# A change to a kernel

A Trainium2 kernel in raw Bass. Each change is traced through the code before it is run; then its result is given, and at the end why.

## The inputs

From the reference program:

~~~python
kernel_name = 'mk_conv_attn_hybrid_d2_conv_nchw256_r4_436eb7'
~~~

The reference program's inputs, by name, type and shape:

~~~text
x: float32 [16, 64, 16, 16]
L0_conv_W1: float32 [64, 64]
L0_conv_b1: float32 [64]
L0_conv_Wl: float32 [9, 256, 128]
L0_conv_bl: float32 [9, 128]
L0_conv_Wr: float32 [9, 256, 128]
L0_conv_Wf: float32 [128, 256]
L0_conv_bf: float32 [256]
L0_conv_W2: float32 [64, 64]
L0_conv_b2: float32 [64]
L1_attn_W_in: float32 [64, 256]
L1_attn_b_in: float32 [256]
L1_attn_W_conv: float32 [128, 128]
L1_attn_b_conv: float32 [128]
L1_attn_A_log: float32 [128, 16]
L1_attn_W_bc: float32 [128, 32]
L1_attn_b_bc: float32 [32]
L1_attn_W_dt: float32 [128, 128]
L1_attn_b_dt: float32 [128]
L1_attn_W_out: float32 [128, 64]
L1_attn_b_out: float32 [64]
L1_ffn_Wr: float32 [64, 8]
L1_ffn_br: float32 [8]
L1_ffn_ln_g: float32 [8, 64]
L1_ffn_ln_b: float32 [8, 64]
L1_ffn_W1: float32 [8, 64, 256]
L1_ffn_b1: float32 [8, 256]
L1_ffn_W2: float32 [8, 256, 64]
L1_ffn_b2: float32 [8, 64]
~~~

## The kernel

This version passes the check below. Parts that the changes do not touch are left out, as marked.

~~~python
import concourse.bass as bass
from concourse import mybir
from contextlib import ExitStack
B, D, HW = 16, 64, 256
HALF = B // 2
G = HALF
T = 2 * HW
HID, NODES, NE = 128, 64, 9
NODE = {"A": (0, 32), "B": (32, 48), "C": (48, 64)}
EDGES = [("A", "B"), ("B", "A"), ("A", "C"), ("C", "A"), ("B", "C"), ("C", "B"), ("A", "A"), ("B", "B"), ("C", "C")]
INNER, ST = 128, 16
BLK = INNER // ST
NBLK = INNER // BLK
SLOTS = NBLK // 2
CHUNKS = 4
# ... lines 16 to 21 stand in the diff
for _name, _n in (("b1", EXP * KC), ("bl", NE), ("b_in", 2), ("b_conv", 1), ("b_dt", 1),
                  ("b_out", 1), ("b2", EXP), ("cb2", 1), ("ln_g", EXP), ("ln_b", EXP)):
    R[_name] = _at
# ... lines 25 to 31 stand in the diff
prep1 cols_ev wmt_ev a_exp a_neg a_selx prep2 wz bz b1c wbr ffn_g ffn_h ffn_l
cen1 sq1 var1 ln1 rs1 xn1 z_mm g_mm xc sg
dtz_mm b_mm c_rep_mm sp_abs sp_exp sp_ln sp_relu cs dt u dt_out u_out dt_in0 dt_in1 dhi dlo dt_pe u_in0 u_in1 u_in2 u_in3 col0 aexp
bm scan cm ysum
yg po t1 cen2 sq2 var2 ln2 rs2 lnq rq tn xn2 xh2 xl2
lg lgb m1 dd ex s1 ms1 o1 e2 m2 s2 s2r ms2 o2 den rden num wt wn wtr wtc wt_out wb0 wb1 wb2
f1 gl f2 me acc out_sem""".split()
def rep(ap, axis, n):
    v = ap.unsqueeze(axis)
    return v.broadcast_to([*v.shape[:axis], n, *v.shape[axis + 1:]])
def build(nc, x, cW1, cb1, Wl, bl, Wr, Wf, bf, cW2, cb2, W_in, b_in, W_conv, b_conv, A_log, W_bc, b_bc,
          W_dt, b_dt, W_out, b_out, fWr, fbr, ln_g, ln_b, W1, b1, W2, b2, out):
# ... lines 44 to 46 left out
    AX = mybir.AxisListType.X
    dt_dram = nc.dram_tensor("dt_scratch", (2, BLK, NBLK, T), fp32, kind="Internal").ap()
    u_dram = nc.dram_tensor("u_scratch", (2, BLK, NBLK, T), fp32, kind="Internal").ap()
    w_dram = nc.dram_tensor("w_scratch", (2, 2 * EXP, HW), fp32, kind="Internal").ap()
    ctx = ExitStack()
    with ctx:
        def sb(name, shape, dt=fp32):
            return ctx.enter_context(nc.sbuf_tensor(name, shape, dt))
        S = {n: ctx.enter_context(nc.semaphore(n)) for n in SEMS}
        def since(eng, name, count):
            if count <= 0:
                return
            eng.wait_ge(S[name], count)
        def so_far(g, ahead):
            return min(g + ahead, G)
# ... lines 62 to 72 left out
        ident = sb("ident", [128, 128])
# ... lines 74 to 76 left out
        gsel = sb("gsel", [128, NBLK])
# ... lines 78 to 85 left out
        cols = sb("cols", [128, NROWS])
# ... lines 87 to 95 left out
        Aneg = sb("Aneg", [128, NBLK])
        Aexp = sb("Aexp", [128, NBLK])
# ... lines 98 to 105 left out
        W2s = sb("W2s", [128, EXP, KC, D])
        b1c = sb("b1c", [128, EXP * KC])
# ... lines 108 to 117 left out
        av = sb("av", [128, NBLK, T])
        ub = sb("ub", [128, NBLK, T])
        RING = 8
        hs = sb("hs", [128, RING, 2, T])
        ygs = sb("ygs", [128, T])
        t1 = sb("t1s", [128, 2, HW])
        sq2 = sb("sq2s", [128, HW])
        rs2 = sb("rs2s", [128, HW])
        rqs = sb("rqs", [128, HW])
# ... lines 127 to 132 stand in the diff
        wbs = sb("wbs", [128, EXP, HW])
        hb = sb("hb", [128, 4, T])
        mes = sb("mes", [128, 4, HW])
        acc = sb("accs", [128, 2, HW])
        def within(buf, at, shape):
            n = 1
            for d in shape:
                n *= d
            names = "abcd"[:len(shape)]
            view = buf[:, at:at + n]
            if len(shape) > 1:
                view = view.rearrange("p (" + " ".join(names) + ") -> p " + " ".join(names), **dict(zip(names[1:], shape[1:])))
            return view, at + n
        gn = hs[:, :, :, :].rearrange("p a b t -> p (a b t)")[:, 0:HALF * HW].rearrange("p (b f) -> p b f", b=HALF)
        buf0 = av[:, :, :].rearrange("p m t -> p (m t)")
        buf1 = ub[:, :, :].rearrange("p m t -> p (m t)")
        sel0 = hs[:, RING - 1, :, :].rearrange("p a t -> p (a t)")[:, 0:4 * 128].rearrange("p (m n) -> p m n", m=4)
        B0 = hs[:, RING - 2, 0, :]
        W1g = wbs[:, :, :]
        W1r = hb[:, :, :].rearrange("p r t -> p (r t)").rearrange("p (e f) -> p e f", e=EXP)
        Wrs_raw, at = within(buf0, 0, [NE, 2, HID])
        Wls, at = within(buf0, at, [NE, 2, HID])
# ... lines 155 to 160 stand in the diff
        Asel, at = within(buf1, at, [ST, BLK])
        cb1s, at = within(buf1, at, [NODES])
        cW1bd, at = within(buf1, at, [2 * NODES])
        rows, at = within(buf1[0:NROWS], at, [128])
        assert at <= NBLK * T
        P = ctx.enter_context(nc.psum_tensor("P", [128, 8, 512], fp32))
        BB = 2
        XD, XA, XB, XC, YS = 3, 4, 5, 6, 7
        v = nc.vector
        a_ = nc.scalar
        pe = nc.tensor
        gp = nc.gpsimd
        chances = P[:, XC, 64:64 + 4 * EXP].rearrange("p (c e) -> p c e", e=EXP)
        def gbank(g):
            return XC if g < 2 else XB
# ... lines 176 to 201 left out
                    sp_.wait_ge(S["dt_out"], 16 * (g + 1))
                if 4 * c not in BY_PE:
                    sp_.dma_start(av[:, 4 * c:4 * c + 4, :], rep(dt_dram[p][:, 4 * c:4 * c + 4, :], 0, ST)).then_inc(S[f"dt_in{c}"], 16)
                if c == (g == 0):
                    sp_.wait_ge(S["u_out"], 16 * (g + 1))
                sp_.dma_start(ub[:, 4 * c:4 * c + 4, :], rep(u_dram[p][:, 4 * c:4 * c + 4, :], 0, ST)).then_inc(S[f"u_in{c}"], 16)
        def sp_weights(sp_, g):
            sp_.wait_ge(S["wt_out"], 16 * (g + 1))
            if g == 0:
                sp_.wait_ge(S["ffn_l"], 1)
            since(sp_, "me", EXP * g)
            for r, (lo, hi) in enumerate(((0, 2), (2, 4), (4, 8))):
                for h in range(2):
                    sp_.dma_start(wbs[64 * h:64 * h + 64, lo:hi, :],
                                  rep(w_dram[g % 2][EXP * h + lo:EXP * h + hi, :], 0, 64)).then_inc(S[f"wb{r}"], 16)
        def sp_out(sp_, g, p):
            sp_.wait_ge(S["acc"], EXP * (g + 1))
            for h in range(2):
                sp_.dma_start(ov[h, :, g:g + 1, :], acc[64 * h:64 * h + 64, p:p + 1, :]).then_inc(S["out_sem"], 16)
        @block.sync
        def _(sp_):
# ... lines 223 to 236 left out
            def row(name, ap, off=0):
                sp_.dma_start(rows[R[name] + off:R[name] + off + ap.shape[0], 0:ap.shape[-1]], ap).then_inc(S["ld_rows"], 16)
            row("b1", b1.rearrange("e (k f) -> (e k) f", f=128))
            row("bl", bl)
            sp_.dma_start(rows[R["b_in"]:R["b_in"] + 1, :], b_in[0:INNER].unsqueeze(0)).then_inc(S["ld_rows"], 16)
            sp_.dma_start(rows[R["b_in"] + 1:R["b_in"] + 2, :].rearrange("p (q c e) -> p q c e", q=4, c=4),
                          b_in[INNER:2 * INNER].rearrange("(c q e) -> q c e", c=4, q=4).unsqueeze(0)).then_inc(S["ld_rows"], 16)
            row("b_conv", b_conv.unsqueeze(0))
            row("b_dt", b_dt.unsqueeze(0))
            sp_.dma_start(bbc[:, :], b_bc.rearrange("(a s) -> a s", a=2)).then_inc(S["ld_rows"], 16)
            for h in range(2):
# ... lines 248 to 253 stand in the diff
            for h in range(2):
                sp_.dma_start(W1r[64 * h:64 * h + 64, :, :], W1.rearrange("e d n -> d e n")).then_inc(S["ld_ffn"], 16)
            sp_.dma_start(W2s[:, :, :, :], W2.rearrange("e (k p) d -> p e k d", p=128)).then_inc(S["ld_dup"], 16)
            for h in range(2):
                sp_.dma_start(Wrt[64 * h:64 * h + 64, h, :], fWr).then_inc(S["ld_dup"], 16)
            sp_.dma_start(brs[:, :], rep(fbr, 0, 128)).then_inc(S["ld_dup"], 16)
            for g in range(2):
# ... lines 261 to 269 left out
        def step_input(eng, by, g, p):
# ... lines 271 to 274 left out
            by.tensor_tensor(dts[:, p, :], rl[:, :], sp[:, :], ALU.add).then_inc(S["dt"], 1)
            eng.wait_ge(S["dt"], g + 1)
            by.tensor_tensor(u[:, :], dts[:, p, :], xc[:, p, :], ALU.mult).then_inc(S["u"], 1)
        def pool_restart(eng, g, c):
            if 4 * c not in BY_PE:
                since(eng, f"dt_in{c}", loads(c, g))
            gp.memset(av[:, 4 * c:4 * c + 4, :].rearrange("p m (h f) -> p m h f", h=2)[:, :, :, 0:1], 0.0).then_inc(S["col0"], 1)
        def pool_slot(eng, g, p, n):
            eng.wait_ge(S["scan"], SLOTS * g + n + 1)
            if n == 0:
                eng.wait_ge(S["cs"], g + 1)
            at = (SLOTS * g + n) % RING
# ... lines 287 to 293 stand in the diff
            else:
                eng.wait_ge(S["acc"], EXP * g + e)
                prev = acc[:, p, :]
            gp.tensor_tensor(acc[:, p, :], prev, mes[:, e % 4, :], ALU.add).then_inc(S["acc"], 1)
        def pool_dlo(eng, g):
            eng.wait_ge(S["dhi"], g + 1)
            gp.tensor_tensor(D2[0:64, :], dts[64:128, g % 2, :], D2[64:128, :], ALU.subtract).then_inc(S["dlo"], 1)
        def pool_x2(eng, g):
# ... lines 302 to 304 left out
            since(eng, "acc", EXP * g)
            gp.tensor_tensor(X2[64:128, :], xnt2[:, :], X2[0:64, :], ALU.subtract).then_inc(S["xl2"], 1)
        def pool_router(eng, g):
            eng.wait_ge(S["xl2"], g + 1)
            eng.wait_ge(S["o2"], g + 1)
            gp.tensor_tensor(rt[:, 9], rt[:, 8], rep(rv[:, 2], 2, EXP), ALU.mult).then_inc(S["num"], 1)
            eng.wait_ge(S["num"], g + 1)
            gp.tensor_tensor(rt[:, 10], rt[:, 9], rt[:, 4], ALU.add).then_inc(S["wt"], 1)
            eng.wait_ge(S["wt"], g + 1)
            eng.wait_ge(S["rden"], g + 1)
            since(eng, "wtr", 2 * g)
            gp.tensor_tensor(rt[:, 11], rt[:, 10], rep(rv[:, 5], 2, EXP), ALU.mult).then_inc(S["wn"], 1)
        @block.gpsimd
        def _(eng):
            gp.memset(cW1bd[:, :], 0.0).then_inc(S["k_cw1"], 1)
            gp.memset(ident[:, :], 0.0).then_inc(S["k_zero"], 1)
            gp.memset(avg_m[:, :], 0.0).then_inc(S["k_zero"], 1)
            gp.memset(cW2bd[:, :], 0.0).then_inc(S["k_zero"], 1)
            gp.memset(Wrt[:, :, :], 0.0).then_inc(S["k_zero"], 1)
# ... lines 324 to 329 stand in the diff
            for h in range(2):
                gp.memset(avg_m[64 * h:64 * h + 64, 64 * h:64 * h + 64], 1.0 / D).then_inc(S["k_misc"], 1)
            eng.wait_ge(S["k_misc"], 2)
            gp.affine_select(out=ident[:, :], in_=ident[:, :], compare_op=ALU.not_equal, fill=1.0, base=0,
                             pattern=[[-1, 128]], channel_multiplier=1).then_inc(S["k_ident"], 1)
            pv = pair_m[:, :].rearrange("p (a b) -> p a b", b=2)
            gp.affine_select(out=pv, in_=pv, compare_op=ALU.is_ge, fill=0.0, base=0,
                             pattern=[[-2, 64], [0, 2]], channel_multiplier=1).then_inc(S["k_sel"], 1)
            gp.affine_select(out=gsel[:, :], in_=gsel[:, :], compare_op=ALU.is_ge, fill=0.0, base=0,
                             pattern=[[-BLK, NBLK]], channel_multiplier=1).then_inc(S["k_sel"], 1)
            eng.wait_ge(S["k_sel"], 2)
            gp.affine_select(out=pv, in_=pv, compare_op=ALU.is_ge, fill=0.0, base=1,
                             pattern=[[2, 64], [0, 2]], channel_multiplier=-1).then_inc(S["k_sel"], 1)
            gp.affine_select(out=gsel[:, :], in_=gsel[:, :], compare_op=ALU.is_ge, fill=0.0, base=BLK - 1,
                             pattern=[[BLK, NBLK]], channel_multiplier=-1).then_inc(S["k_sel"], 1)
            gp.memset(epst[:, :], EPS).then_inc(S["k_misc"], 1)
            gp.memset(eps2t[:, :], EPS * EPS).then_inc(S["k_misc"], 1)
            gp.memset(onet[:, :], 1.0).then_inc(S["k_misc"], 1)
            for e in range(EXP):
                gp.memset(rank[:, :, e:e + 1], float(EXP - e)).then_inc(S["k_misc"], 1)
            eng.wait_ge(S["k_ident"], 1)
            gp.tensor_tensor(cen_m[:, :], ident[:, :], avg_m[:, :], ALU.subtract).then_inc(S["k_misc"], 1)
            for k, m in enumerate(BY_PE):
                gp.tensor_tensor(selD[:, k, :].rearrange("p (s e) -> p s e", e=BLK), rep(ident[:, BLK * k:BLK * k + BLK], 1, ST),
                                 rep(ident[:, BLK * m:BLK * m + BLK], 1, ST), ALU.add).then_inc(S["k_seld"], 1)
            for m in range(4):
                gp.tensor_copy(sel0[:, m, :].rearrange("p (s e) -> p s e", e=BLK),
                               rep(ident[:, BLK * m:BLK * m + BLK], 1, ST)).then_inc(S["k_sel0"], 1)
            eng.wait_ge(S["ld_wr"], 32)
            for ti, t in enumerate("ABC"):
                e0, e1, e2 = node_edges(t)
                gp.tensor_tensor(Wrsum[:, ti], Wrs_raw[:, e0], Wrs_raw[:, e1], ALU.add).then_inc(S["wrs_ready"], 1)
            eng.wait_ge(S["wrs_ready"], 3)
            for ti, t in enumerate("ABC"):
                gp.tensor_tensor(Wrsum[:, ti], Wrsum[:, ti], Wrs_raw[:, node_edges(t)[2]], ALU.add).then_inc(S["wrs_ready"], 1)
            eng.wait_ge(S["ld_ffn"], 32)
            eng.wait_ge(S["cols_ev"], 1)
            gp.tensor_tensor(W1g[:, :, :], W1r[:, :, :], rep(cols[:, R["ln_g"]:R["ln_g"] + EXP], 2, FH),
                             ALU.mult).then_inc(S["ffn_g"], 1)
            eng.wait_ge(S["ffn_h"], 1)
            gp.tensor_tensor(W1L[:, :, :], W1g[:, :, :], W1H[:, :, :], ALU.subtract).then_inc(S["ffn_l"], 1)
# ... lines 371 to 376 left out
            def body(i, p, nxt, nxt2, prev):
                q = 1 - p
                def weighted(lo):
                    if prev is not None:
                        for e in range(lo, lo + 2):
# ... lines 382 to 387 left out
                if nxt is not None:
                    step_input(eng, gp, nxt, q)
# ... lines 390 to 399 left out
                if nxt is not None:
                    eng.wait_ge(S["cm"], SLOTS * i + 6)
                    if prev is not None:
                        eng.wait_ge(S["acc"], EXP * prev + 4)
# ... lines 404 to 421 left out
        def act_lnA1(eng, g, bank=XD):
            eng.wait_ge(S["cen1"], g + 1)
            since(eng, "var1", g)
            a_.activation(sq[:, :], P[:, bank, 0:HW], ACT.Square).then_inc(S["sq1"], 1)
        def act_lnA2(eng, g, bank=XD):
            eng.wait_ge(S["var1"], g + 1)
            since(eng, "xn1", g)
            a_.activation(rs[:, :], P[:, bank, HW:T], ACT.Ln, bias=epst[:, 0:1]).then_inc(S["ln1"], 1)
            eng.wait_ge(S["ln1"], g + 1)
            a_.activation(rs[:, :], rs[:, :], ACT.Exp, scale=-0.5).then_inc(S["rs1"], 1)
        def act_siluz(eng, g):
# ... lines 433 to 436 left out
            a_.activation(xc[:, g % 2, :], P[:, XA, :], ACT.Silu, bias=bz[:, 0:1]).then_inc(S["xc"], 1)
        def act_silug(eng, g):
            eng.wait_ge(S["g_mm"], g + 1)
            since(eng, "yg", g - 2)
            a_.activation(sg[:, g % 3, :], P[:, gbank(g), :], ACT.Silu, bias=cols[:, R["b_in"] + 1:R["b_in"] + 2]).then_inc(S["sg"], 1)
        def act_abs(eng, g):
            eng.wait_ge(S["dtz_mm"], g + 1)
            since(eng, "dt", g)
            a_.activation(sp[:, :], P[:, XA, :], ACT.Abs, bias=cols[:, R["b_dt"]:R["b_dt"] + 1]).then_inc(S["sp_abs"], 1)
        def act_softplus(eng, g):
            eng.wait_ge(S["sp_abs"], g + 1)
            a_.activation(sp[:, :], sp[:, :], ACT.Exp, scale=-1.0).then_inc(S["sp_exp"], 1)
            eng.wait_ge(S["sp_exp"], g + 1)
            a_.activation(sp[:, :], sp[:, :], ACT.Ln, bias=onet[:, 0:1]).then_inc(S["sp_ln"], 1)
        def act_c(eng, g, p, bank=XC):
            eng.wait_ge(S["c_rep_mm"], g + 1)
            since(eng, "cm", SLOTS * (g - 1))
            a_.activation(Cs[:, p, :], P[:, bank, :], ACT.Identity, bias=bbcol[:, 1:2]).then_inc(S["cs"], 1)
        def act_dhi(eng, g):
            eng.wait_ge(S["dt"], g + 1)
            since(eng, "dt_pe", len(BY_PE) * g)
            a_.activation(D2[64:128, :], dts[64:128, g % 2, :], ACT.Copy).then_inc(S["dhi"], 1)
        def act_decay(eng, g, *blocks):
            for m in blocks:
                steps = av[:, m, :].rearrange("p (h f) -> p h f", h=2)[:, :, 1:HW]
                if m in BY_PE:
                    eng.wait_ge(S["dt_pe"], len(BY_PE) * g + BY_PE.index(m) + 1)
                    since(eng, "scan", SLOTS * (g - 1) + m // 2 + 1)
                    dt_of = P[:, (YS, XA)[m % 2], :].rearrange("p (h f) -> p h f", h=2)[:, :, 1:HW]
                elif g == 0 and m < 4:
                    eng.wait_ge(S["pdt"], m + 1)
                    dt_of = P[:, (YS, XB)[m % 2], :].rearrange("p (h f) -> p h f", h=2)[:, :, 1:HW]
# ... lines 469 to 472 left out
                a_.activation(steps, dt_of, ACT.Exp, scale=Aneg[:, m:m + 1]).then_inc(S["aexp"], 1)
        def act_lnF1(eng, g):
            eng.wait_ge(S["cen2"], g + 1)
            since(eng, "var2", g)
            a_.activation(sq2[:, :], P[:, XB, 0:HW], ACT.Square).then_inc(S["sq2"], 1)
        def act_rs2(eng, g):
            a_.activation(rs2[:, :], P[:, XB, HW:T], ACT.Ln, bias=epst[:, 0:1]).then_inc(S["ln2"], 1)
        def act_rq(eng, g):
            a_.activation(rqs[:, :], P[:, XB, HW:T], ACT.Ln, scale=1.0 + EPS, bias=eps2t[:, 0:1]).then_inc(S["lnq"], 1)
        def act_rs2_exp(eng, g):
            eng.wait_ge(S["ln2"], g + 1)
            a_.activation(rs2[:, :], rs2[:, :], ACT.Exp, scale=-0.5).then_inc(S["rs2"], 1)
        def act_rq_exp(eng, g):
            eng.wait_ge(S["lnq"], g + 1)
            a_.activation(rqs[:, :], rqs[:, :], ACT.Exp, scale=-0.5).then_inc(S["rq"], 1)
# ... lines 488 to 499 left out
                act_rs2(eng, g)
                act_rq_exp(eng, g)
                act_rs2_exp(eng, g)
        def act_router(eng, g):
            eng.wait_ge(S["dd"], g + 1)
            a_.activation(chances, rt[:, 1], ACT.Exp).then_inc(S["ex"], 1)
# ... lines 506 to 512 stand in the diff
        def act_gelu(eng, g, p):
            for r in (2 * p, 2 * p + 1):
                eng.wait_ge(S["f1"], EXP * KC * g + r + 1)
                since(eng, "f2", EXP * KC * g + max(r - 3, 0))
                a_.activation(hb[:, r % 4, :], P[:, (XA, XB)[r % 2], :], ACT.Gelu, bias=b1c[:, r:r + 1]).then_inc(S["gl"], 1)
        @block.scalar
        def _(eng):
# ... lines 520 to 523 left out
            a_.preload_act_table_set("natural_log_exp_and_others")
            eng.wait_ge(S["k_misc"], 4)
            eng.wait_ge(S["gn_var"], 1)
            a_.activation(gvar[:, :], P[:, 0, 2 * HALF:3 * HALF], ACT.Ln, bias=epst[:, 0:1]).then_inc(S["gn_ln"], 1)
            eng.wait_ge(S["gn_ln"], 1)
            a_.activation(grs[:, :], gvar[:, :], ACT.Exp, scale=-0.5).then_inc(S["gn_rs"], 1)
            eng.wait_ge(S["prep1"], 4)
            eng.wait_ge(S["wmt_ev"], 2)
            a_.activation(Aexp[:, :], P[:, 7, 192:192 + NBLK], ACT.Exp).then_inc(S["a_exp"], 1)
            eng.wait_ge(S["r_add"], 3)
            for b in (0, HALF // 2):
                part = rT[:, :, :].rearrange("p (h b) n -> p h b n", h=2)[:, :, b:b + HALF // 2, :]
                a_.activation(part, part, ACT.Relu, scale=1.0 / 3.0).then_inc(S["r_ready"], 1)
            eng.wait_ge(S["ffn_g"], 1)
            a_.activation(W1H[:, :, :], W1g[:, :, :], ACT.Copy).then_inc(S["ffn_h"], 1)
            def body(i, p, nxt, nxt2, prev):
# ... lines 540 to 562 left out
                if prev is not None:
                    a_.preload_act_table_set("gelu_and_others")
# ... lines 565 to 570 left out
                if nxt2 is not None:
                    a_.preload_act_table_set("silu_and_others")
                    act_siluz(eng, nxt2)
                    act_silug(eng, nxt2)
                a_.preload_act_table_set("natural_log_exp_and_others")
# ... lines 576 to 584 left out
            a_.preload_act_table_set("silu_and_others")
            act_siluz(eng, 0)
            a_.preload_act_table_set("natural_log_exp_and_others")
# ... lines 588 to 590 left out
            a_.activation(B0, P[:, BB, :], ACT.Identity, bias=bbcol[:, 0:1]).then_inc(S["b0"], 1)
# ... lines 592 to 597 left out
            a_.preload_act_table_set("silu_and_others")
# ... lines 599 to 601 left out
            a_.preload_act_table_set("natural_log_exp_and_others")
# ... lines 603 to 610 left out
            a_.preload_act_table_set("gelu_and_others")
# ... lines 612 to 617 left out
        def dve_slot(eng, g, n):
# ... lines 619 to 621 left out
            if g == 0 and n < 2:
                eng.wait_ge(S["pu"], 2 * n + 2)
                eng.wait_ge(S["b0"], 1)
                v.tensor_tensor(ring, ring, rep(B0, 1, 2), ALU.mult).then_inc(S["bm"], 1)
            else:
# ... lines 627 to 629 left out
                v.scalar_tensor_tensor(out=ring, in0=rep(P[:, BB, :], 1, 2), scalar=bbcol[:, 0:1], in1=ub[:, 2 * n:2 * n + 2, :],
                                       op0=ALU.add, op1=ALU.mult).then_inc(S["bm"], 1)
            eng.wait_ge(S["bm"], SLOTS * g + n + 1)
            eng.wait_ge(S["aexp"], NBLK * g + 2 * n + 2)
# ... lines 634 to 636 left out
            v.tensor_tensor_scan(hs[:, (SLOTS * g + n) % RING].rearrange("p a t -> p (a t)"), av[:, 2 * n:2 * n + 2, :].rearrange("p a t -> p (a t)"),
                                 ring.rearrange("p a t -> p (a t)"), 0.0, ALU.mult, ALU.add).then_inc(S["scan"], 1)
        def dve_xn(eng, g, bank=XD):
            eng.wait_ge(S["rs1"], g + 1)
            since(eng, "g_mm", g)
            v.tensor_tensor(xnt[:, :], P[:, bank, 0:HW], rs[:, :], ALU.mult).then_inc(S["xn1"], 1)
        def dve_relu(eng, g):
            bdt = cols[:, R["b_dt"]:R["b_dt"] + 1]
            eng.wait_ge(S["sp_abs"], g + 1)
            since(eng, "u_out", 16 * g)
            if g == 1:
                eng.wait_ge(S["pu"], 4)
            v.tensor_scalar(rl[:, :], P[:, XA, :], bdt, 0.0, ALU.add, ALU.max).then_inc(S["sp_relu"], 1)
        def dve_gate(eng, g):
# ... lines 651 to 653 left out
            v.tensor_tensor(ygs[:, :], P[:, YS, :], sg[:, g % 3, :], ALU.mult).then_inc(S["yg"], 1)
        def dve_t1(eng, g, p):
            eng.wait_ge(S["po"], g + 1)
            v.scalar_tensor_tensor(out=t1[:, p, :], in0=P[:, XC, 0:HW], scalar=cols[:, R["b_out"]:R["b_out"] + 1],
                                   in1=res[:, slice(g * HW, g * HW + HW)], op0=ALU.add, op1=ALU.add).then_inc(S["t1"], 1)
        def dve_lnF(eng, g):
            eng.wait_ge(S["rs2"], g + 1)
            since(eng, "lg", 2 * g)
            v.tensor_tensor(tns[:, :], P[:, XB, 0:HW], rs2[:, :], ALU.mult).then_inc(S["tn"], 1)
        def dve_xn2(eng, g, between=None):
            eng.wait_ge(S["rq"], g + 1)
            since(eng, "xl2", g)
            for h in range(2):
                q = slice(64 * h, 64 * h + 64)
                v.tensor_tensor(xnt2[:, HW * h:HW * h + HW], P[q, XB, 0:HW], rqs[q, :], ALU.mult).then_inc(S["xn2"], 1)
            if between is not None:
                between()
            since(eng, "f1", EXP * KC * g)
            for h in range(2):
                q = slice(64 * h, 64 * h + 64)
                if h == 1 and between is None:
                    dve_router1(eng, g)
                v.tensor_tensor(X2[0:64, HW * h:HW * h + HW], P[q, XB, 0:HW], rqs[q, :], ALU.mult).then_inc(S["xh2"], 1)
        def dve_router1(eng, g):
            logits = P[:, XC, 0:4 * EXP].rearrange("p (c e) -> p c e", e=EXP)
            eng.wait_ge(S["lg"], 2 * (g + 1))
            v.tensor_reduce(rv[:, 0], logits, AX, ALU.max).then_inc(S["m1"], 1)
            eng.wait_ge(S["m1"], g + 1)
            since(eng, "ex", g)
            v.tensor_tensor(rt[:, 1], logits, rep(rv[:, 0], 2, EXP), ALU.subtract).then_inc(S["dd"], 1)
        def dve_router2(eng, g, norm=None):
            bc = lambda k: rep(rv[:, k], 2, EXP)
            ranked = P[:, XC, 128:128 + 4 * EXP].rearrange("p (c e) -> p c e", e=EXP)
            eng.wait_ge(S["ex"], g + 1)
            since(eng, "wn", g)
            v.scalar_tensor_tensor(out=ranked, in0=chances, scalar=1.0, in1=rank[:, :, :], op0=ALU.is_ge, op1=ALU.mult).then_inc(S["s1"], 1)
            eng.wait_ge(S["s1"], g + 1)
            v.tensor_reduce(rv[:, 1], ranked, AX, ALU.max).then_inc(S["ms1"], 1)
            eng.wait_ge(S["ms1"], g + 1)
            v.tensor_tensor(rt[:, 4], ranked, bc(1), ALU.is_equal).then_inc(S["o1"], 1)
            eng.wait_ge(S["o1"], g + 1)
            v.scalar_tensor_tensor(out=rt[:, 5], in0=rt[:, 4], scalar=-2.0, in1=chances, op0=ALU.mult, op1=ALU.add).then_inc(S["e2"], 1)
            eng.wait_ge(S["e2"], g + 1)
            v.tensor_reduce(rv[:, 2], rt[:, 5], AX, ALU.max).then_inc(S["m2"], 1)
# ... lines 698 to 700 left out
            v.tensor_tensor(rt[:, 6], rt[:, 5], bc(2), ALU.is_equal).then_inc(S["s2"], 1)
            v.tensor_scalar(rv[:, 4], rv[:, 2], 1.0, None, ALU.add).then_inc(S["den"], 1)
            eng.wait_ge(S["s2"], g + 1)
            v.tensor_tensor(rt[:, 7], rt[:, 6], rank[:, :, :], ALU.mult).then_inc(S["s2r"], 1)
            eng.wait_ge(S["den"], g + 1)
            v.reciprocal(rv[:, 5], rv[:, 4]).then_inc(S["rden"], 1)
            eng.wait_ge(S["s2r"], g + 1)
            v.tensor_reduce(rv[:, 3], rt[:, 7], AX, ALU.max).then_inc(S["ms2"], 1)
# ... lines 709 to 721 stand in the diff
            for b in range(HALF):
                if b % (HALF // 2) == 0:
                    eng.wait_ge(S["ld_x%d" % (b // (HALF // 2))], 32)
                v.bn_stats(stats[:, b, :], rv3[:, b, :]).then_inc(S["gn_stat"], 1)
            eng.wait_ge(S["gn_stat"], HALF)
            for b in range(HALF):
                v.bn_aggr(mv[:, b, :], stats[:, b, :]).then_inc(S["gn_agg"], 1)
# ... lines 729 to 732 left out
            v.tensor_tensor(gdev[:, 0, :], mv[:, :, 0], gmean[:, :], ALU.subtract).then_inc(S["gn_dev"], 1)
            eng.wait_ge(S["gn_dev"], 2)
            v.tensor_tensor(gdev[:, 0, :], gdev[:, 0, :], gdev[:, 0, :], ALU.mult).then_inc(S["gn_dsq"], 1)
            eng.wait_ge(S["gn_dsq"], 1)
            v.tensor_tensor(gdev[:, 1, :], gdev[:, 0, :], mv[:, :, 1], ALU.add).then_inc(S["gn_dsq"], 1)
            eng.wait_ge(S["gn_rs"], 1)
            for b in range(HALF):
                v.tensor_scalar(gn[:, b, :], rv3[:, b, :], gmean[:, b:b + 1], grs[:, b:b + 1], ALU.subtract, ALU.mult).then_inc(S["gn_out"], 1)
            eng.wait_ge(S["k_ident"], 1)
            v.tensor_reduce(mask8[:, :], ident[:, :].rearrange("p (j e) -> p e j", e=BLK), AX, ALU.add).then_inc(S["k_mask"], 1)
            eng.wait_ge(S["ld_wssm"], 160)
            eng.wait_ge(S["k_mask"], 1)
            v.tensor_tensor(Asel[:, :, :], rep(Als[:, :], 2, BLK), rep(mask8[:, :], 1, ST), ALU.mult).then_inc(S["a_selx"], 1)
            def features(fh):
                for c in range(2):
                    eng.wait_ge(S["ht_mm"], 2 * fh + c + 1)
                    v.tensor_tensor(hT[:, fh].rearrange("p (h b) n -> p b h n", h=2)[:, 4 * c:4 * c + 4],
                                    P[:, 2 * fh + c, :].rearrange("p (b h n) -> p b h n", h=2, n=NODES),
                                    rep(rep(cb1s[:, :], 1, 2), 1, 4), ALU.add).then_inc(S["ht_ev"], 1)
# ... lines 752 to 757 left out
            for ti, t in enumerate("ABC"):
                lo, hi = NODE[t]
                for fh in range(2):
                    v.tensor_reduce(mu[:, ti, fh, :], hT[:, fh, :, lo:hi], AX, ALU.add).then_inc(S["mu_ready"], 1)
            eng.wait_ge(S["mu_ready"], 6)
            for ti, t in enumerate("ABC"):
                lo, hi = NODE[t]
                v.tensor_scalar(mu[:, ti], mu[:, ti], 1.0 / (hi - lo), None, ALU.mult).then_inc(S["mu_ready"], 1)
            eng.wait_ge(S["prep1"], 4)
            v.tensor_copy(bbcol[:, :], P[:, 7, 208:210]).then_inc(S["bbcol"], 1)
            v.tensor_copy(cols[:, :], P[:, 7, 0:NROWS]).then_inc(S["cols_ev"], 1)
# ... lines 769 to 771 left out
            for ti, t in enumerate("ABC"):
                e0, e1, e2 = (R["bl"] + i for i in node_edges(t))
                v.tensor_tensor(blsum[:, ti:ti + 1], cols[:, e0:e0 + 1], cols[:, e1:e1 + 1], ALU.add).then_inc(S["bls_ready"], 1)
            eng.wait_ge(S["bls_ready"], 3)
            for ti, t in enumerate("ABC"):
                e2 = R["bl"] + node_edges(t)[2]
                v.tensor_tensor(blsum[:, ti:ti + 1], blsum[:, ti:ti + 1], cols[:, e2:e2 + 1], ALU.add).then_inc(S["bls_ready"], 1)
# ... lines 779 to 781 left out
            for h in range(2):
                q = slice(64 * h, 64 * h + 64)
# ... lines 784 to 786 left out
            v.tensor_tensor(bz[:, :], P[:, 7, 128:129], cols[:, R["b_conv"]:R["b_conv"] + 1], ALU.add).then_inc(S["bz"], 1)
            eng.wait_ge(S["a_exp"], 1)
            v.tensor_scalar(Aneg[:, :], Aexp[:, :], -1.0, None, ALU.mult).then_inc(S["a_neg"], 1)
            for i in range(2):
                v.tensor_copy(Wrep[:, i], rep(Wbcs[:, ST * i:ST * i + ST], 2, BLK)).then_inc(S["wbr"], 1)
            for ti, t in enumerate("ABC"):
                eng.wait_ge(S["c_mm"], 3)
                v.tensor_scalar(cT[:, ti, :], P[:, 6, B * ti:B * ti + B], blsum[:, ti:ti + 1], None, ALU.add).then_inc(S["c_ev"], 1)
            eng.wait_ge(S["c_ev"], 3)
            eng.wait_ge(S["o_mm"], 3)
            for ti, t in enumerate("ABC"):
                lo, hi = NODE[t]
                n = hi - lo
                bank, at = ((4, 0), (5, 0), (5, B * n))[ti]
                v.tensor_tensor(rT[:, :, lo:hi], P[:, bank, at:at + B * n].rearrange("p (b n) -> p b n", n=n),
                                rep(cT[:, ti, :], 2, n), ALU.add).then_inc(S["r_add"], 1)
            eng.wait_ge(S["k_zero"], 7)
# ... lines 804 to 809 stand in the diff
                eng.wait_ge(S["out_mm"], c + 1)
                v.tensor_tensor(gn[:, 2 * c:2 * c + 2, :], P[:, c, :].rearrange("p (b f) -> p b f", f=HW),
                                rep(bfs[:, :], 1, 2), ALU.add).then_inc(S["out_ev"], 1)
            def residual(c):
                eng.wait_ge(S["y_mm"], c + 1)
                v.scalar_tensor_tensor(out=res[:, 512 * c:512 * c + 512], in0=P[:, MIXED[c], :], scalar=cols[:, R["cb2"]:R["cb2"] + 1],
                                       in1=res[:, 512 * c:512 * c + 512], op0=ALU.add, op1=ALU.add).then_inc(S["res_ready"], 1)
# ... lines 817 to 822 left out
            outputs(3)
            dve_relu(eng, 0)
            step_input(eng, v, 0, 0)
            residual(2)
            residual(3)
            def body(i, p, nxt, nxt2, prev):
                q = 1 - p
# ... lines 830 to 836 stand in the diff
                if prev is not None:
                    dve_gate(eng, prev)
                if i > 0 and nxt is not None:
                    dve_relu(eng, nxt)
                if prev is not None:
                    dve_t1(eng, prev, q)
                dve_slot(eng, i, 1)
# ... lines 844 to 850 left out
                if i == 0:
                    eng.wait_ge(S["prep2"], 3)
                    v.tensor_tensor(b1c[:, :], P[:, XB, 0:EXP * KC], cols[:, R["b1"]:R["b1"] + EXP * KC], ALU.add).then_inc(S["b1c"], 1)
# ... lines 854 to 863 left out
                if nxt is None:
# ... lines 865 to 867 left out
                    v.tensor_tensor(last, last, rep(Cs[:, p, :], 1, 2), ALU.mult).then_inc(S["cm"], 1)
                experts(6)
            for i in range(G):
                body(i, i % 2, i + 1 if i + 1 < G else None, i + 2 if i + 2 < G else None, i - 1 if i > 0 else None)
            dve_gate(eng, G - 1)
            dve_t1(eng, G - 1, 1)
            dve_xn2(eng, G - 1, lambda: dve_lnF(eng, G - 1))
            eng.wait_ge(S["xh2"], 2 * G)
# ... lines 876 to 882 stand in the diff
            if k == 0:
                since(eng, "yg", g)
                eng.wait_ge(S["aexp"], NBLK * g + 15)
            for q in range(4):
                n = 2 * k + q // 2
                last = pe.matmul(P[32 * q:32 * q + 32, YS, :], selS[:, k, :], hs[:, (SLOTS * g + n) % RING, q % 2, :],
# ... lines 889 to 895 stand in the diff
            pe.matmul(P[:, bank, HW:T], avg_m[:, :], sq[:, :], start=True, stop=True).then_inc(S["var1"], 1)
        def pe_projz(eng, g):
            eng.wait_ge(S["xn1"], g + 1)
            since(eng, "sp_relu", g)
            if g == 1:
                eng.wait_ge(S["cs"], 1)
            since(eng, "aexp", NBLK * (g - 1))
            since(eng, "gl", EXP * KC * (g - 2) - 1)
# ... lines 904 to 906 left out
        def pe_projg(eng, g):
# ... lines 908 to 910 left out
            since(eng, "gl", EXP * KC * (g - 2))
# ... lines 912 to 920 left out
            pe.matmul(P[:, BB, :], Wrep[:, 0].rearrange("p s e -> p (s e)"), xc[:, g % 2, :], start=True, stop=True).then_inc(S["b_mm"], 1)
        def pe_c(eng, g, bank=XC):
            if bank == XC:
                eng.wait_ge(S["sg"], g + 1)
            else:
                eng.wait_ge(S["sp_relu"], g + 1)
            since(eng, "t1", g - 1)
# ... lines 928 to 934 stand in the diff
            last.then_inc(S["po"], 1)
        def pe_cenF(eng, g, p):
            eng.wait_ge(S["t1"], g + 1)
            since(eng, "gl", EXP * KC * g)
            pe.matmul(P[:, XB, 0:HW], cen_m[:, :], t1[:, p, :], start=True, stop=True).then_inc(S["cen2"], 1)
        def pe_varF(eng, g):
            eng.wait_ge(S["sq2"], g + 1)
            pe.matmul(P[:, XB, HW:T], avg_m[:, :], sq2[:, :], start=True, stop=True).then_inc(S["var2"], 1)
        def pe_spread(eng, g, m):
# ... lines 944 to 946 left out
            elif m == 9:
                eng.wait_ge(S["sp_relu"], so_far(g, 2))
            else:
                eng.wait_ge(S["aexp"], NBLK * g + m - 1)
            pe.matmul(P[:, (YS, XA)[m % 2], :], selD[:, m - BY_PE[0], :], D2[:, :],
                      start=True, stop=True).then_inc(S["dt_pe"], 1)
        def pe_dt0(eng, m):
            if m >= 2:
                eng.wait_ge(S["aexp"], m - 1)
            pe.matmul(P[:, (YS, XB)[m % 2], :], sel0[:, m, :], dts[:, 0, :], start=True, stop=True).then_inc(S["pdt"], 1)
        def pe_u0(eng, m):
            pe.matmul(P[:, m % 2, :], sel0[:, m, :], u[:, :], start=True, stop=True).then_inc(S["pu"], 1)
        def pe_router(eng, g):
            eng.wait_ge(S["cs"], so_far(g, 3))
            pe.matmul(P[:, XC, 0:4 * EXP], ident[:, :], rep(brs[:, :], 1, 4), start=True, stop=False).then_inc(S["lgb"], 1)
            eng.wait_ge(S["tn"], g + 1)
            for q in range(2):
                pe.matmul(P[:, XC, 2 * EXP * q:2 * EXP * q + 2 * EXP], tns[:, 128 * q:128 * q + 128],
# ... lines 965 to 974 stand in the diff
                eng.wait_ge(S["xl2"], g + 1)
                eng.wait_ge(S["sp_relu"], so_far(g, 2))
                eng.wait_ge(S["aexp"], NBLK * so_far(g, 2))
            if r >= 2:
                eng.wait_ge(S["gl"], EXP * KC * g + r - 1)
            bank = (XA, XB)[r % 2]
            pe.matmul(P[:, bank, :], W1H[:, e, 128 * k:128 * k + 128], X2[:, :], start=True, stop=False)
            pe.matmul(P[:, bank, :], W1L[:, e, 128 * k:128 * k + 128], X2[:, :], start=False, stop=True).then_inc(S["f1"], 1)
        def pe_f2(eng, g, r):
# ... lines 984 to 998 stand in the diff
                pe_f1(eng, g, 2 * p)
                pe_f1(eng, g, 2 * p + 1)
            if p > 0:
                pe_f2(eng, g, 2 * p - 2)
                pe_f2(eng, g, 2 * p - 1)
        def pe_warm(eng, n, bank=YS):
# ... lines 1005 to 1007 left out
        def _(eng):
# ... lines 1009 to 1027 left out
            pe.transpose(P[:, 7, 0:NROWS], rows[:, :], ident[0:NROWS, 0:NROWS]).then_inc(S["prep1"], 1)
            eng.wait_ge(S["ld_wssm"], 160)
            pe.transpose(P[:, 7, 128:192], Wins[0:64, 0:128], ident[0:64, 0:64]).then_inc(S["prep1"], 1)
            eng.wait_ge(S["a_selx"], 1)
            pe.matmul(P[:, 7, 192:192 + NBLK], Asel[:, :, :].rearrange("p s e -> p (s e)"), gsel[:, :], start=True, stop=True).then_inc(S["prep1"], 1)
            eng.wait_ge(S["bbx"], 1)
            pe.transpose(P[:, 7, 208:210], bbx[:, :, :].rearrange("p s e -> p (s e)"), ident[0:2, 0:2]).then_inc(S["prep1"], 1)
            eng.wait_ge(S["wrs_ready"], 6)
            eng.wait_ge(S["ht_ev"], 4)
            for ti, t in enumerate("ABC"):
                lo, hi = NODE[t]
                n = hi - lo
                bank, at = ((4, 0), (5, 0), (5, B * n))[ti]
                for fh in range(2):
                    last = pe.matmul(P[:, bank, at:at + B * n], Wrsum[:, ti, fh, :], hT[:, fh, :, lo:hi], start=(fh == 0), stop=(fh == 1))
# ... lines 1043 to 1046 left out
            pe.matmul(P[:, 7, 128:129], Wcv[:, :], cols[:, R["b_in"]:R["b_in"] + 1], start=True, stop=True).then_inc(S["prep2"], 1)
# ... lines 1048 to 1087 left out
            eng.wait_ge(S["k_sel0"], 4)
# ... lines 1089 to 1107 left out
            eng.wait_ge(S["aexp"], 4)
            eng.wait_ge(S["ld_ffn"], 32)
            for e in range(EXP):
                for k in range(KC):
                    last = pe.matmul(P[:, XB, KC * e + k:KC * e + k + 1], W1r[0:64, e, 128 * k:128 * k + 128],
                                     cols[0:64, R["ln_b"] + e:R["ln_b"] + e + 1], start=True, stop=True)
# ... lines 1114 to 1116 left out
            def body(i, p, nxt, nxt2, prev):
                q = 1 - p
                if prev is not None:
                    pe_po(eng, prev)
                pe_spread(eng, i, 8)
                pe_spread(eng, i, 9)
                if prev is not None:
                    pe_cenF(eng, prev, q)
# ... lines 1125 to 1131 stand in the diff
                if nxt is not None:
                    pe_c(eng, nxt)
                pe_spread(eng, i, 12)
                if nxt2 is not None:
                    pe_cenA(eng, nxt2)
                if prev is not None:
                    pe_router(eng, prev)
# ... lines 1139 to 1160 left out
                    pe_b(eng, nxt)
                if nxt2 is not None:
                    pe_dtz(eng, nxt2)
                for k in range(4):
                    if k == 3 and nxt is None:
                        pe_warm(eng, 10, XB)
                    pe_sum(eng, i, k)
# ... lines 1168 to 1173 stand in the diff
            pe_po(eng, G - 1)
            pe_warm(eng, 2)
            pe_cenF(eng, G - 1, 1)
            pe_warm(eng, 4)
            pe_varF(eng, G - 1)
            pe_warm(eng, 6)
            pe_router(eng, G - 1)
# ... lines 1181 to 1189 left out
_INS = [('x', 'x'), ('L0_conv_W1', 'cW1'), ('L0_conv_b1', 'cb1'), ('L0_conv_Wl', 'Wl'), ('L0_conv_bl', 'bl'),
# ... lines 1191 to 1195 left out
        ('L1_ffn_W2', 'W2'), ('L1_ffn_b2', 'b2')]
# ... lines 1197 to 1211 left out
~~~

## The check

Each version is built for the chip and then run in the instruction-level simulator with its race detector on. The run must end, and the outputs must be finite and agree with the reference within bounds. A version can fail by a data race, a semaphore race, a deadlock, NaN or inf, wrong values, a read of memory that it has not written, or a refusal by the build. The simulator fills memory that was never written with NaN and refuses most reads of bytes that still belong to an earlier tile. The race detector takes semaphore waits and drains, with what follows from them, as order. Queue order serves between TensorE's matmuls and transposes, except in the row-tile case below; on another engine it does not order a compute instruction's write after an earlier compute instruction's read, whatever the distance. It also counts as data races, when nothing orders them, two engines on one PSUM bank and 32-partition quadrant, reads included; two matmuls from different row tiles of one tiling mode into one bank and quadrant; and two Pool instructions in which different Q7 cores both read or both write the same 16 partitions, the cores being counted from each operand's start partition. A wait on an engine's compute instruction covers its earlier compute instructions. Most reads of SBUF or PSUM bytes last written under another tensor's name are refused, padding included.

## Change 1, to the kernel above

~~~diff
--- before.py
+++ after.py
@@ -16,6 +16,7 @@
 BY_PE = (8, 9, 10, 11, 12, 13, 14, 15)
 EXP, FH = 8, 256
 KC = FH // 128
+PAIRS = EXP // 2
 NROWS = EXP * KC + NE + 2 + 1 + 1 + 1 + EXP + 1 + EXP + EXP
 EPS = 1e-5
 R, _at = {}, 0
@@ -25,7 +26,7 @@
     _at += _n
 assert _at == NROWS
 SEMS = """ld_x0 ld_x1 ld_rows ld_wgn ld_wr ld_wl ld_wf ld_wssm ld_ffn ld_dup
-pdt pu k_sel0 b0
+pdt pu k_sel0 b0 ld_b2 k_b2 b2a b2b b2m b2l bias
 gn_stat gn_agg gn_avg gn_dev gn_dsq gn_var gn_ln gn_rs gn_out
 k_zero k_ident k_sel k_misc k_selu k_seld k_mask k_cw1 bbx bbcol
 ht_mm ht_ev mu_ready wrs_ready o_mm c_mm bls_ready c_ev r_add r_ready out_mm out_ev y_mm res_ready
@@ -127,6 +128,8 @@
         tns = sb("tns", [128, HW])
         xnt2 = sb("xnt2", [64, T])
         X2 = sb("X2", [128, T], f32r)
+        b2t = sb("b2t", [128, EXP, 128], f32r)
+        b2mask = sb("b2mask", [128, 2, 6])
         rt = sb("rt", [128, 12, 4, EXP])
         rv = sb("rv", [128, 8, 4])
         wT = sb("wT", [2 * EXP, HW])
@@ -155,6 +158,11 @@
         hT, at = within(buf0, at, [2, B, NODES])
         Wrsum, at = within(buf1, 0, [3, 2, HID])
         rT, at = within(buf1, at, [B, NODES])
+        b2all, at = within(buf1, at, [128])
+        b2hi, at = within(buf1, at, [128])
+        b2st, b2hi = b2all[64:128], b2hi[64:128].bitcast(f32r)
+        b2w = b2t[64:128, 0:4, :]
+        b2sel = b2t[64:128, 4:8, :].rearrange("p e f -> p (e f)")
         Wfs, at = within(buf1, at, [HW])
         bfs, at = within(buf1, at, [HW])
         Wcv, at = within(buf1, at, [INNER])
@@ -248,6 +256,10 @@
                 for name, ap in (("b_out", b_out.unsqueeze(0)), ("b2", b2), ("cb2", cb2.unsqueeze(0)), ("ln_g", ln_g), ("ln_b", ln_b)):
                     n = ap.shape[0]
                     sp_.dma_start(rows[R[name]:R[name] + n, 64 * h:64 * h + 64], ap).then_inc(S["ld_rows"], 16)
+            sp_.wait_ge(S["k_b2"], 1)
+            for k in range(2):
+                for h in range(2):
+                    sp_.dma_start(b2st[32 * k:32 * k + EXP, 64 * h:64 * h + 64], b2).then_inc(S["ld_b2"], 16)
             sp_.wait_ge(S["k_zero"], 7)
             for h in range(2):
                 sp_.dma_start(cW2bd[64 * h:64 * h + 64, 64 * h:64 * h + 64], cW2).then_inc(S["ld_wf"], 16)
@@ -287,7 +299,7 @@
             gp.tensor_tensor(hs[:, at, :, :], hs[:, at, :, :],
                              rep(Cs[:, p, :], 1, 2), ALU.mult).then_inc(S["cm"], 1)
         def pool_acc(eng, g, p, e):
-            eng.wait_ge(S["me"], EXP * g + e + 1)
+            eng.wait_ge(S["me"], PAIRS * g + e // 2 + 1)
             if e == 0:
                 since(eng, "out_sem", 32 * g)
                 prev = t1[:, p, :]
@@ -324,6 +336,7 @@
             gp.memset(pair_m[:, :], 0.5).then_inc(S["k_zero"], 1)
             gp.memset(gsel[:, :], 1.0).then_inc(S["k_zero"], 1)
             gp.memset(selS[:, :, :], 0.0).then_inc(S["k_zero"], 1)
+            gp.memset(b2all, 0.0).then_inc(S["k_b2"], 1)
             gp.memset(Wzs[:, :, :], 0.0).then_inc(S["k_zero"], 1)
             gp.memset(Wgs[:, :, :], 0.0).then_inc(S["k_zero"], 1)
             eng.wait_ge(S["k_zero"], 9)
@@ -506,7 +519,7 @@
         def act_wt(eng, g):
             eng.wait_ge(S["wtr"], 2 * (g + 1))
             since(eng, "wt_out", 16 * g)
-            a_.activation(wT[:, :], P[0:2 * EXP, XD, 0:HW], ACT.Copy).then_inc(S["wtc"], 1)
+            a_.activation(wT[:, :], P[0:2 * EXP, YS, 0:HW], ACT.Copy).then_inc(S["wtc"], 1)
             eng.wait_ge(S["wtc"], g + 1)
             since(eng, "wb2", 32 * (g - 1))
             eng.dma_start(w_dram[g % 2], wT[:, :]).then_inc(S["wt_out"], 16)
@@ -709,13 +722,12 @@
             eng.wait_ge(S["ms2"], g + 1)
             v.tensor_tensor(rt[:, 8], rt[:, 7], bc(3), ALU.is_equal).then_inc(S["o2"], 1)
         def dve_expert(eng, g, e):
-            if e % 2 == 0:
-                eng.wait_ge(S["f2"], EXP * KC * g + 2 * KC * (e // 2 + 1))
-                eng.wait_ge(S[f"wb{min(e // 2, 2)}"], 32 * (g + 1))
-            since(eng, "acc", EXP * g + max(e - 3, 0))
-            v.scalar_tensor_tensor(out=mes[:, e % 4, :], in0=P[:, (XC, XD)[e // 2 % 2], HW * (e % 2):HW * (e % 2) + HW],
-                                   scalar=cols[:, R["b2"] + e:R["b2"] + e + 1], in1=wbs[:, e, :],
-                                   op0=ALU.add, op1=ALU.mult).then_inc(S["me"], 1)
+            j = e // 2
+            eng.wait_ge(S["f2"], EXP * KC * g + 2 * KC * (j + 1))
+            eng.wait_ge(S[f"wb{min(j, 2)}"], 32 * (g + 1))
+            since(eng, "acc", EXP * g + max(e - 2, 0))
+            v.tensor_tensor(mes[:, 2 * (j % 2):2 * (j % 2) + 2, :].rearrange("p e f -> p (e f)"), P[:, (XC, XD)[j % 2], :],
+                            wbs[:, e:e + 2, :].rearrange("p e f -> p (e f)"), ALU.mult).then_inc(S["me"], 1)
         @block.vector
         def _(eng):
             rv3 = res[:, :].rearrange("p (b f) -> p b f", b=HALF)
@@ -804,6 +816,22 @@
             for k in range(4):
                 v.tensor_copy(selS[:, k, BLK * k:BLK * k + BLK], mask8[:, :]).then_inc(S["k_selu"], 1)
             eng.wait_ge(S["k_sel"], 4)
+            eng.wait_ge(S["ld_b2"], 64)
+            low = slice(64, 128)
+            pairs = lambda at: ident[low, at:at + EXP].rearrange("p (j k) -> p j k", k=2)
+            for k in range(2):
+                v.tensor_reduce(b2mask[low, k, 0:4], pairs(64 + 32 * k), AX, ALU.add).then_inc(S["b2a"], 1)
+            v.tensor_copy(b2hi, b2st).then_inc(S["b2a"], 1)
+            v.tensor_reduce(b2mask[low, 0, 4:5], ident[low, 64:128].rearrange("p (j k) -> p k j", k=2)[:, 1:2, :], AX, ALU.add).then_inc(S["b2a"], 1)
+            eng.wait_ge(S["b2a"], 4)
+            v.tensor_tensor(b2mask[low, 0, 0:4], b2mask[low, 0, 0:4], b2mask[low, 1, 0:4], ALU.add).then_inc(S["b2m"], 1)
+            v.tensor_scalar(b2mask[low, 0, 5:6], b2mask[low, 0, 4:5], -1.0, 1.0, ALU.mult, ALU.add).then_inc(S["b2m"], 1)
+            v.tensor_tensor(b2st[32:64], b2st[32:64], b2hi[32:64], ALU.subtract).then_inc(S["b2m"], 1)
+            eng.wait_ge(S["b2m"], 3)
+            for j in range(4):
+                v.tensor_scalar(b2w[:, j, :], b2st, b2mask[low, 0, j:j + 1], None, ALU.mult).then_inc(S["b2l"], 1)
+            for k in range(2):
+                v.tensor_copy(b2sel[:, HW * k:HW * k + HW], b2mask[low, 0, 5 - k:6 - k].broadcast_to([64, HW])).then_inc(S["b2l"], 1)
             eng.wait_ge(S["ld_wf"], 64)
             eng.wait_ge(S["ht_mm"], 4)
             def outputs(c):
@@ -830,7 +858,6 @@
                 def experts(lo):
                     if prev is not None:
                         dve_expert(eng, prev, lo)
-                        dve_expert(eng, prev, lo + 1)
                 dve_slot(eng, i, 0)
                 if i == 0:
                     dve_xn(eng, 1)
@@ -876,7 +903,7 @@
             v.tensor_tensor(X2[64:128, :], xnt2[:, :], X2[0:64, :], ALU.subtract).then_inc(S["xl2"], 1)
             dve_router1(eng, G - 1)
             dve_router2(eng, G - 1)
-            for e in range(EXP):
+            for e in range(0, EXP, 2):
                 dve_expert(eng, G - 1, e)
         def pe_sum(eng, g, k):
             eng.wait_ge(S["cm"], SLOTS * g + 2 * k + 2)
@@ -889,7 +916,7 @@
                                  start=(k == 0), stop=(k == 3))
             last.then_inc(S["ysum"], 1)
         def pe_cenA(eng, g, bank=XD):
-            since(eng, "me", EXP * (g - 3))
+            since(eng, "me", PAIRS * (g - 3))
             pe.matmul(P[:, bank, 0:HW], cen_m[:, :], res[:, slice(g * HW, g * HW + HW)], start=True, stop=True).then_inc(S["cen1"], 1)
         def pe_varA(eng, g, bank=XD):
             eng.wait_ge(S["sq1"], g + 1)
@@ -928,7 +955,7 @@
             pe.matmul(P[:, bank, :], Wrep[:, 1].rearrange("p s e -> p (s e)"), xc[:, g % 2, :], start=True, stop=True).then_inc(S["c_rep_mm"], 1)
         def pe_po(eng, g):
             eng.wait_ge(S["yg"], g + 1)
-            since(eng, "me", EXP * g)
+            since(eng, "me", PAIRS * g)
             eng.wait_ge(S["sg"], so_far(g, 3))
             for h in range(2):
                 last = pe.matmul(P[64 * h:64 * h + 64, XC, 0:HW], Wouts[:, :], ygs[:, HW * h:HW * h + HW], start=True, stop=True)
@@ -965,10 +992,9 @@
                           Wrt[:, :, :].rearrange("p h e -> p (h e)"), start=False, stop=(q == 1)).then_inc(S["lg"], 1)
         def pe_wt(eng, g):
             eng.wait_ge(S["wn"], g + 1)
-            eng.wait_ge(S["xn1"], so_far(g, 4))
-            since(eng, "me", EXP * g)
+            eng.wait_ge(S["aexp"], NBLK * so_far(g, 2))
             for q in range(2):
-                pe.transpose(P[0:2 * EXP, XD, 128 * q:128 * q + 128], rt[:, 11, 2 * q:2 * q + 2, :].rearrange("p h e -> p (h e)"), ident[:, :]).then_inc(S["wtr"], 1)
+                pe.transpose(P[0:2 * EXP, YS, 128 * q:128 * q + 128], rt[:, 11, 2 * q:2 * q + 2, :].rearrange("p h e -> p (h e)"), ident[:, :]).then_inc(S["wtr"], 1)
         def pe_f1(eng, g, r):
             e, k = r // KC, r % KC
             if r == 0:
@@ -984,15 +1010,17 @@
             e, k = r // KC, r % KC
             eng.wait_ge(S["gl"], EXP * KC * g + r + 1)
             pair = r // (2 * KC)
-            if r == 0:
-                eng.wait_ge(S["e2"], g + 1)
-            if r == 2 * KC:
-                eng.wait_ge(S["wtc"], g + 1)
-            if r % (2 * KC) == 0 and pair >= 2:
-                eng.wait_ge(S["me"], EXP * g + 2 * (pair - 1))
+            if r % (2 * KC) == 0:
+                if r == 0:
+                    eng.wait_ge(S["e2"], g + 1)
+                if r == 2 * KC:
+                    eng.wait_ge(S["xn1"], so_far(g, 4))
+                if pair >= 2:
+                    eng.wait_ge(S["me"], PAIRS * g + pair - 1)
+                pe.matmul(P[:, (XC, XD)[pair % 2], :], b2w[:, pair, :], b2sel, start=True, stop=False).then_inc(S["bias"], 1)
             for h in range(2):
                 last = pe.matmul(P[64 * h:64 * h + 64, (XC, XD)[pair % 2], HW * (e % 2):HW * (e % 2) + HW], W2s[:, e, k, :],
-                                 hb[:, r % 4, HW * h:HW * h + HW], start=(k == 0), stop=(k == KC - 1))
+                                 hb[:, r % 4, HW * h:HW * h + HW], start=False, stop=(k == KC - 1 and e % 2 == 1))
             last.then_inc(S["f2"], 1)
         def pe_pair(eng, g, p):
             if p < EXP:
@@ -1125,7 +1153,7 @@
                 pe_spread(eng, i, 10)
                 if prev is not None:
                     eng.wait_ge(S["xn1"], so_far(prev, 3))
-                    since(eng, "me", EXP * prev)
+                    since(eng, "me", PAIRS * prev)
                     pe_warm(eng, 2, XD)
                     pe_varF(eng, prev)
                 pe_spread(eng, i, 11)
@@ -1168,6 +1196,7 @@
             for i in range(G):
                 if i == 1:
                     eng.wait_ge(S["ld_dup"], 64)
+                    eng.wait_ge(S["b2l"], 6)
                     eng.wait_ge(S["ffn_l"], 1)
                     eng.wait_ge(S["b1c"], 1)
                 body(i, i % 2, i + 1 if i + 1 < G else None, i + 2 if i + 2 < G else None, i - 1 if i > 0 else None)
~~~

### Trace

1. The hunks, in order.
   - `PAIRS = EXP // 2` = 4.
   - New semaphores `ld_b2 k_b2 b2a b2b b2m b2l bias`.
   - New SBUF tensors `b2t` [128,8,128] f32r and `b2mask` [128,2,6].
   - `b2all` and `b2hi` are placed in `buf1`, shifting later views by 256 elements.
   - Four DMAs of `b2` into `b2st`.
   - `pool_acc` waits on `me` by pairs.
   - Memset of `b2all`.
   - `act_wt` reads bank YS instead of XD.
   - `dve_expert` handles two experts with one `tensor_tensor` and one `me` increment.
   - DVE preparation of mask, weights and selector.
   - `experts` and the tail step by two.
   - `pe_cenA`, `pe_po` and the varF block wait on `PAIRS` multiples.
   - `pe_wt` writes YS and waits on `aexp`.
   - `pe_f2` gets a bias matmul; its own matmuls use start=False.
   - PE waits `b2l` 6 at i == 1.

2. `buf1` layout. Wrsum takes 768 elements and rT 1024, so `b2all` is 1792..1919 and `b2hi` 1920..2047. The whole is 8192 elements, guarded by the assert. Could ub loads overwrite `b2st` early? The printed ub loads from `u_dram` follow `u_out`, hence `u` of g=0, which DVE issues after the whole preparation. A wait on an engine's compute instruction covers its earlier compute instructions, so those loads are ordered.

3. First writers of `b2st`. The memset writes zeros on all 128 partitions and increments `k_b2`. Sync waits for 1 and then writes rows 64..71 and 96..103 in both column halves: four DMAs, 64 in total, which is what DVE waits for. Rows 72..95 and 104..127 hold zeros. No byte is unwritten.

4. Mask values. `pairs(64)` sums ident columns 64..71 in twos, giving 1 on local row r for j = r // 2, r < 8. `pairs(96)` does this for rows 32..39. `b2a` reaches 4 before the sum. Column 4 is 1 on odd rows, and column 5 becomes 1 minus it. `b2sel` takes column 5 (even) for k=0 and column 4 (odd) for k=1, so expert 2j fills columns 0..255 and 2j+1 fills 256..511. Rows 32..39 become b2 minus its rounded value, so the matmul adds high and low parts. Two-input DVE operands start at partition 64 or at 96 together, hence in one quadrant. `b2m` 3 precedes the readers, and `b2l` gets 4 + 2 = 6.

5. Bias matmul. lhsT is [64,128], rhs [64,512] and the output [128,512], exactly one bank. start=True clears and sets the bits over the bank. The Trainium skill's PSUM page says that a later matmul without the first flag adds where the bit is set, so the four r values of a pair accumulate. Pair 0 waits for `e2`, the last read of `chances` in XC. Pair 1 waits for `xn1` at g+4, which covers XD use by `pe_cenA(nxt2)`. Pairs 2 and 3 wait for `me` at 4g+1 and 4g+2, the readers of the same bank. These counts are right.

6. YS for the transposes. `aexp` 16·(g+2) covers the ACT reads of the spreads in iteration i = g+1. Does `pe_sum` overwrite YS before `act_wt` reads it? The `wtc` wait left `pe_f2`. At pair 2 `me` depends on `dve_expert(g,0)`, whose `wb0` depends on `wt_out`, issued after `wtc`. If the pairs precede `pe_sum`, this orders the two. The deciding body lines 1139 to 1160 are left out, as are tail lines 1181 to 1189 where a default-bank `pe_warm` could matter. No finding rests there.

7. `mes` ring. Pair j uses slots 2(j%2) and the next. e=4 reuses slots 0,1 and waits for acc 8g+2; e=6 waits for 8g+4; e=0 waits for 8g, beyond the needed 8(g-1)+6. `pool_acc` for e=7 waits for me 4g+4 and reads slot 3. The former second expert of each pair waited for the same acc values, so the ring adds no new cycle.

8. All remaining waits on `me` need the new scale, because a group now raises it by 4, not 8. `pe_cenA`, `pe_po`, the varF block, `pe_f2` and `pool_acc` are changed. `sp_weights` is printed and no hunk touches it: `since(sp_, "me", EXP * g)`. Is this merely stronger, or unreachable?
   - g=0: the count is 0, no wait, and the weights load. `dve_expert` for e=0,2,4,6 of g=0 takes `me` to 4.
   - g=1: sync waits for `me` ≥ 8. With `me` at 4, the other four increments can only come from `dve_expert(1, ·)`.
   - `dve_expert(eng, 1, 0)` first waits for `wb0` ≥ 32·2 = 64. `wb0` gets 32 from g=0, and its other 32 come from the two DMAs in `sp_weights(1)`, which are behind the `me` wait.
   - So sync waits for DVE's increments 5 to 8, and DVE waits for sync's DMAs. The cycle is closed.
   - A middle group would be no better: g=4 would ask for 32 where 16 can exist before its weights. g=7 would ask for 56 against 28.

9. Could another instruction raise `me` and break the cycle? The printed increment is solely in `dve_expert`, and the changed consumers all assume four per group. Extra increments would break those counts. `dve_expert(1, 0)` is reached in body i=2 through `experts`, where prev = 1, and the group count G = 8 guarantees that this happens.

10. Weighing. The bias arithmetic, the ring and the bank guards hold on the printed lines. The YS reuse is only possibly weak and rests on left-out order. The stale `EXP * g` in `sp_weights` stops sync and DVE on every schedule at the second group. The forecast is a run that never ends: a deadlock.

Verdict before the run: it deadlocks (chance of passing: 3 in 100).

### Result

The version deadlocked.

~~~text
DeadlockException: Deadlock detected!
simulate(): machine quiescent with 42 timeline(s) still parked — deadlock:
  core 0 I-1293: parked on SemWait { wait: SyncWait { sync_type: semaphore, id: 244, ant_name: Some("f1"), wait_mode: sem_ge_imm, wait_value: Some(29), wait_reg: None }, receive_overhead_ns: 4 }
  core 0 I-162: parked on SemWait { wait: SyncWait { sync_type: semaphore, id: 247, ant_name: Some("me"), wait_mode: sem_ge_imm, wait_value: Some(8), wait_reg: None }, receive_overhead_ns: 0 }
  core 0 I-2427: parked on SemWait { wait: SyncWait { sync_type: semaphore, id: 241, ant_name: Some("wb0"), wait_mode: sem_ge_imm, wait_value: Some(64), wait_reg: None }, receive_overhead_ns: 11 }
  core 0 I-3683: parked on SemWait { wait: SyncWait { sync_type: semaphore, id: 247, ant_name: Some("me"), wait_mode: sem_ge_imm, wait_value: Some(5), wait_reg: None }, receive_overhead_ns: 29 }
[cut]
~~~

## Trying a fix

Step 8 found it: `since(sp_, "me", EXP * g)` gives `me` 8, `dve_expert(1, 0)` gives `wb0` 64. `me` 5 fits `pool_acc` or `pe_f2`, and `f1` 29 is `act_gelu` at r=12, both downstream. The message is cut. No other printed `me` wait keeps the old scale.

~~~diff
--- before.py
+++ after.py
@@ -218,5 +218,5 @@
             if g == 0:
                 sp_.wait_ge(S["ffn_l"], 1)
-            since(sp_, "me", EXP * g)
+            since(sp_, "me", PAIRS * g)
             for r, (lo, hi) in enumerate(((0, 2), (2, 4), (4, 8))):
                 for h in range(2):
~~~

With `PAIRS * g`, group 1 waits for `me` 4, which group 0 supplies; group 7 waits for 28. Each count still covers every earlier read of `wbs`, so the reload stays ordered. The remaining risk is what the deadlock hid: bank YS between `pe_wt` and `act_wt`, above all a tail `pe_warm` in left-out lines, or a left-out wait on `me`. Passing is likelier than not. Chance of passing: 82 in 100.

The patched version passed the check.

The run confirms that the stale scale caused the deadlock, and no second fault appeared behind it; the patched version was not run on a chip. The patch cures the fault: `sp_weights` now waits for all reads of `wbs` by earlier groups and for no more. It takes back no part of the change. The left-out lines around bank YS raised nothing in the check.

## Why change 1 failed

A wait can end only if the increments it counts can come before whatever the waiting queue holds back; the code's own counts decide that. Before the change `dve_expert` raised `me` once per expert, so `EXP * g` meant exactly that earlier groups had finished reading `wbs`. A chip would hang too (not run): the Trainium skill's "Debugging Trainium Hangs" names unsatisfiable semaphore waits as a cause.

The trace in hindsight. The forecast was right, by the real cause. Step 8 decided it, and its counts hold when recounted. Step 6 left the reuse of YS open on left-out body and tail lines; the patched version keeps those transposes in YS and passed the check, so that doubt is settled for the simulator only.

To carry over. When a change alters how many times a semaphore is raised per group, list every wait on that semaphore, in unchanged code and on every queue too, and recompute its targets: what can be raised before each wait must be able to reach its target, and the target must still cover the accesses that the wait guards.
